# A change to a kernel

A Trainium2 kernel in raw Bass. Each change is traced through the code before it is run; then its result is given, and at the end why.

## The inputs

From the reference program:

~~~python
kernel_name = 'mk_decoder_preln_d2_seqx_r8_70d41b'
~~~

The reference program's inputs, by name, type and shape:

~~~text
x: float32 [64, 128, 128]
ctx_1024: float32 [64, 77, 128]
mask_BxS2_ik0: int32 [64, 77]
L0_attn_w_qkv: float32 [384, 128]
L0_attn_b_qkv: float32 [384]
L0_attn_w_out: float32 [128, 128]
L0_attn_b_out: float32 [128]
L0_xattn_ln_g: float32 [128]
L0_xattn_ln_b: float32 [128]
L0_xattn_Wq: float32 [128, 1024]
L0_xattn_Wkv: float32 [128, 2048]
L0_xattn_Wm: float32 [128, 1024]
L0_xattn_Wo: float32 [1024, 128]
L0_xattn_bo: float32 [128]
L0_ffn_router_w: float32 [8, 128]
L0_ffn_w1: float32 [8, 128, 512]
L0_ffn_b1: float32 [8, 512]
L0_ffn_w2: float32 [8, 512, 128]
L0_ffn_b2: float32 [8, 128]
L1_attn_W1: float32 [128, 512]
L1_attn_b1: float32 [512]
L1_attn_W2: float32 [128, 128]
L1_attn_b2: float32 [128]
L1_attn_gamma: float32 [128]
L1_attn_beta: float32 [128]
L1_xattn_Wq: float32 [128, 128]
L1_xattn_bq: float32 [128]
L1_xattn_Wk: float32 [128, 128]
L1_xattn_bk: float32 [128]
L1_xattn_Wv: float32 [128, 128]
L1_xattn_bv: float32 [128]
L1_xattn_Wo: float32 [128, 128]
L1_xattn_bo: float32 [128]
L1_ffn_w_gate: float32 [352, 128]
L1_ffn_w_up: float32 [352, 128]
L1_ffn_w_down: float32 [128, 352]
~~~

## The kernel

This version passes the check below. Parts that the changes do not touch are left out, as marked.

~~~python
from contextlib import ExitStack
import numpy as np
import concourse.bass as bass
from concourse import mybir
F32 = mybir.dt.float32
BF16 = mybir.dt.bfloat16
I32 = mybir.dt.int32
U32 = mybir.dt.uint32
ALU = mybir.AluOpType
ACT = mybir.ActivationFunctionType
AX = mybir.AxisListType
B, S, D = 64, 128, 128
# ... lines 13 to 17 left out
E, FF = 8, 512
CAP = -(-3 * B * S // (2 * E))
# ... lines 20 to 23 left out
def due(value):
    return not isinstance(value, int) or value > 0
def inside(b):
    return not isinstance(b, int) or 0 <= b < B
class Memory:
# ... lines 29 to 36 left out
    def sbuf(self, name, shape, dt=F32):
        return self.ctx.enter_context(self.nc.sbuf_tensor(f"{self.stage}_{name}", list(shape), dt))
    def psum(self, name, shape, dt=F32):
        return self.ctx.enter_context(self.nc.psum_tensor(f"{self.stage}_{name}", list(shape), dt))
    def sem(self, name):
        self.sems.append(self.nc.alloc_semaphore(f"{self.stage}_{name}"))
        return self.sems[-1]
def over_sequences(eng, step, n=B, head=2, tail=2):
    for b in range(head):
        step(b, b % 2, False)
    with eng.Fori(head // 2, (n - tail) // 2) as j:
        for r in range(2):
            step(2 * j + r, r, False)
    for b in range(n - tail, n):
        step(b, b % 2, b == n - 1)
def load_all(nc, pairs, mem):
    sem = mem.sem("loaded")
# ... lines 54 to 62 left out
    def __init__(self, mem, name="ln"):
        self.stats = mem.sbuf(f"{name}_stats", [128, 2, 6])
        self.mv = mem.sbuf(f"{name}_mean_var", [128, 2, 2])
        self.var_eps = mem.sbuf(f"{name}_var_eps", [128, 2])
        self.rstd = mem.sbuf(f"{name}_rstd", [128, 2])
        self.xn = mem.sbuf(f"{name}_xn", [128, 2, D])
        self.stats_done = mem.sem(f"{name}_stats_done")
        self.moments_done = mem.sem(f"{name}_moments_done")
        self.eps_added = mem.sem(f"{name}_eps_added")
        self.rstd_done = mem.sem(f"{name}_rstd_done")
        self.xn_done = mem.sem(f"{name}_xn_done")
def norm_statistics(dve, ln, x, b, p):
    if due(b - 1):
        dve.wait_ge(ln.xn_done, b - 1)
    dve.bn_stats(ln.stats[:, p], x).then_inc(ln.stats_done, 1)
    dve.wait_ge(ln.stats_done, b + 1)
def norm_moments(dve, ln, p):
    dve.bn_aggr(ln.mv[:, p], ln.stats[:, p]).then_inc(ln.moments_done, 1)
def norm_rsqrt(pool, ln, consts, b, p):
    pool.wait_ge(ln.moments_done, b + 1)
    pool.tensor_tensor(ln.var_eps[:, p:p + 1], ln.mv[:, p, 1:2], consts.eps[:, 0:1], ALU.add)\
        .then_inc(ln.eps_added, 1)
    pool.wait_ge(ln.eps_added, b + 1)
    pool.tensor_tensor(ln.rstd[:, p:p + 1], ln.var_eps[:, p:p + 1], consts.minus_half[:, 0:1], ALU.pow)\
        .then_inc(ln.rstd_done, 1)
def norm_apply(dve, ln, x, b, p):
    dve.wait_ge(ln.rstd_done, b + 1)
    dve.tensor_scalar(ln.xn[:, p], x, ln.mv[:, p, 0:1], ln.rstd[:, p:p + 1], ALU.subtract, ALU.mult)\
        .then_inc(ln.xn_done, 1)
def stage_causal_attention(nc, X, w, consts):
    with ExitStack() as ctx:
        mem = Memory(nc, ctx, "a")
# ... lines 95 to 106 left out
        xT = mem.sbuf("xT", [128, 128])
# ... lines 108 to 122 left out
        pm = mem.psum("pm", [128, 512])
        p_xT, p_v, p_y = pf[:, 0:128], pm[:, 0:128], pm[:, 128:256]
        ready = mem.sem("ready")
        xT_made, xT_copied = mem.sem("xT_made"), mem.sem("xT_copied")
# ... lines 127 to 134 left out
        y_made, y_added, bo_added = mem.sem("y_made"), mem.sem("y_added"), mem.sem("bo_added")
        ln = NormBuffers(mem, "ln")
        with nc.Block() as block:
            @block.tensor
            def _(pe):
                def transpose_x(b, p):
                    pe.wait_ge(ln.xn_done, b + 1)
                    if due(4 * b):
                        pe.wait_ge(turned, 4 * b)
                    pe.transpose(p_xT, ln.xn[:, p], consts.ident[:]).then_inc(xT_made, 1)
# ... lines 145 to 164 left out
                def transposes(b, p, u):
                    n = 4 * b + u
                    if u % 2:
                        pe.wait_ge(pn_odd, 2 * b + u // 2 + 1)
                    else:
                        pe.wait_ge(pn_even, 2 * b + u // 2 + 1)
                    if due(n - 1):
                        pe.wait_ge(prT_made, n - 1)
                    for g in range(NG):
                        last = pe.transpose(tr[:, u % 2, 128 * g:128 * g + 128], pn[:, u % 2, g], consts.ident[:])
                    last.then_inc(tr_made, 1)
# ... lines 176 to 186 left out
                def project_out(b):
                    pe.wait_ge(oT_made, b + 1)
                    pe.wait_ge(vx_made, b + 3 if not isinstance(b, int) else min(b + 3, B))
                    pe.matmul(p_y, oT[:], woT[:], start=True, stop=True).then_inc(y_made, 1)
                def step(b, p, last):
                    first = isinstance(b, int) and b == 0
                    ahead = not isinstance(b, int) or b + 2 < B
# ... lines 194 to 224 left out
            def _(dve):
                def rotate(b, p):
# ... lines 227 to 229 left out
                    for n in range(4):
                        dve.scalar_tensor_tensor(out=turn[:, n], in0=pf[:, 128 * n:128 * n + 128],
                                                 scalar=bias[:, n:n + 1], in1=rope[:, n], op0=ALU.add,
                                                 op1=ALU.mult).then_inc(turned, 1)
# ... lines 234 to 239 left out
                    dve.tensor_tensor(qk[:, p], t[:, :, 0], t[:, :, 1], ALU.add).then_inc(roped, 1)
                def spread_values(b, p):
                    dve.wait_ge(v_made, b + 1)
                    if due(4 * b - 4):
                        dve.wait_ge(pv_made, 4 * b - 4)
                    out = vx[:, p].rearrange("p u (g v d) -> p u v g d", v=NU, d=DH)
                    for u in range(NU):
                        pick = lambda t: t.rearrange("p (g u d) -> p u g d", u=NU, d=DH)[:, u]
                        op = dve.tensor_tensor(out[:, u, u], pick(p_v), pick(bv[:]), ALU.add)
                    op.then_inc(vx_made, 1)
                def lowest(b, u):
                    n = 4 * b + u
                    if due(n - 1):
                        dve.wait_ge(exped, n - 1)
                    dve.wait_ge(scored, n + 1)
                    dve.tensor_reduce(low[:, u % 2], sc[:, u % 2].rearrange("p (g k) -> p g k", g=NG),
                                      AX.X, ALU.min).then_inc(low_found, 1)
# ... lines 257 to 265 left out
                def divide_odd(b, u):
# ... lines 267 to 270 left out
                    dve.tensor_tensor(pn[:, 1, :, 0:128], pr[:, 1],
                                      rec[:, 1].unsqueeze(2).broadcast_to([128, NG, 128]), ALU.mult)\
                        .then_inc(pn_odd, 1)
                def copy_out(b):
                    if due(b):
                        dve.wait_ge(y_made, b)
                    dve.wait_ge(pv_made, 4 * b + 4)
                    dve.tensor_copy(oT[:], po[:, 0:128]).then_inc(oT_made, 1)
                def residual(b):
                    dve.wait_ge(bo_added, b + 1)
# ... lines 281 to 298 stand in the diff
                    divide_odd(b, 3)
                    if inside(b + 1):
                        lowest(b + 1, 1)
                    if inside(b - 1):
                        residual(b - 1)
                    if inside(b + 2):
# ... lines 305 to 310 stand in the diff
                        norm_apply(dve, ln, X[:, b + 3], b + 3, 1 - p)
                    if last:
                        copy_out(b)
                        residual(b)
# ... lines 315 to 317 left out
                for b in (0, 1, 2):
                    norm_statistics(dve, ln, X[:, b], b, b % 2)
                    norm_moments(dve, ln, b % 2)
                    if due(b - 1):
                        dve.wait_ge(xT_made, b - 1)
# ... lines 323 to 332 left out
            def _(act):
                def copy_xT(b):
# ... lines 335 to 338 left out
                    act.wait_ge(xT_made, b + 1)
                    act.activation(xT[:], p_xT, ACT.Copy).then_inc(xT_copied, 1)
# ... lines 341 to 353 left out
                def copy_probs(b, u):
# ... lines 355 to 357 left out
                    act.activation(prT[:, u % 2], tr[:, u % 2].rearrange("p (g k) -> p g k", g=NG),
                                   ACT.Copy).then_inc(prT_made, 1)
                def step(b, p, last):
                    for u in range(NU):
                        if u < 2:
                            exponentials(b, u + 2)
                        elif inside(b + 1):
                            exponentials(b + 1, u - 2)
                        copy_probs(b, u)
                        if u == 1 and inside(b + 2):
                            copy_xT(b + 2)
# ... lines 369 to 374 left out
            def _(pool):
                def spread_keys(b, p, u):
# ... lines 377 to 379 left out
                    pool.tensor_tensor(kx[:, p, u], qk[:, p, 1].unsqueeze(1).broadcast_to([128, NG, 128]),
                                       hsel[:, NG * u:NG * u + NG].unsqueeze(2).broadcast_to([128, NG, 128]),
                                       ALU.mult).then_inc(kx_made, 1)
# ... lines 383 to 390 left out
                def add_bias(b):
                    pool.wait_ge(ln.xn_done, b + 1)
                    pool.tensor_tensor(X[:, b], X[:, b], bo[:], ALU.add).then_inc(bo_added, 1)
# ... lines 394 to 414 left out
def stage_memory_attention(nc, X, w, consts):
    NP = XH // 2
    KN = S + CK
    with ExitStack() as ctx:
        mem = Memory(nc, ctx, "b")
# ... lines 420 to 434 left out
        xT = mem.sbuf("xT", [128, 128])
# ... lines 436 to 450 left out
        pm = mem.psum("pm", [128, 512])
# ... lines 452 to 454 left out
        xT_made, xT_copied = mem.sem("xT_made"), mem.sem("xT_copied")
# ... lines 456 to 461 left out
        y_made, y_added, x_written = mem.sem("y_made"), mem.sem("y_added"), mem.sem("x_written")
        ln = NormBuffers(mem, "ln")
# ... lines 464 to 468 left out
        with nc.Block() as block:
# ... lines 470 to 475 left out
                def step(b, p, last):
                    load(b, p)
# ... lines 478 to 480 left out
                def transpose_x(b, p):
                    pe.wait_ge(ln2.xn_done, b + 1)
                    if due(b - 2):
                        pe.wait_ge(y_added, b - 2)
                    pe.transpose(p_xT, ln2.xn[:, p], consts.ident[:]).then_inc(xT_made, 1)
# ... lines 486 to 519 left out
                def transposes(b, i):
                    n = NP * b + i
                    pe.wait_ge(normed, 2 * n + 2)
                    if due(NP // 2 * b + i // 2):
                        pe.wait_ge(prT_odd if i % 2 else prT_even, NP // 2 * b + i // 2)
                    for h in range(2):
                        for t in range(2):
                            o = 256 * h + 128 * t
                            last = pe.transpose(tr[:, i % 2, o:o + 128], pn[:, i % 2, h, 128 * t:128 * t + 128],
                                                consts.ident[:])
                    last.then_inc(tr_made, 1)
# ... lines 531 to 582 left out
            def _(dve):
                def lowest(b, i):
                    n = NP * b + i
                    if due(n - 1):
                        dve.wait_ge(exped, n - 1)
                    dve.wait_ge(scored, n + 1)
                    dve.tensor_reduce(low[:, i % 2], sc[:, i % 2, 0:2 * KN].rearrange("p (h k) -> p h k", h=2),
                                      AX.X, ALU.min).then_inc(low_found, 1)
# ... lines 591 to 614 left out
                def step(b, p, last):
                    ahead = not isinstance(b, int) or b + 2 < B
# ... lines 617 to 665 left out
            def _(act):
                def copy_xT(b):
                    if due(NC_ * b):
                        act.wait_ge(pj_made, NC_ * b)
                    act.wait_ge(xT_made, b + 1)
                    act.activation(xT[:], p_xT, ACT.Identity, bias=gain[:, 1:2], scale=gain[:, 0:1])\
                        .then_inc(xT_copied, 1)
# ... lines 673 to 712 left out
                def copy_out(b, half):
                    if half == 0:
                        if due(b):
                            act.wait_ge(y_made, b)
                    act.wait_ge(pv_made, NP * b + 4 * half + 4)
                    act.activation(oT[:, 4 * half:4 * half + 4], po[:].rearrange("p (i q) -> p i q", i=4),
                                   ACT.Copy).then_inc(oT_made, 1)
# ... lines 720 to 745 left out
            def _(pool):
                def step(b, p, last):
                    if not isinstance(b, int) or b + 2 < B:
                        norm_rsqrt(pool, ln, consts, b + 2, p)
                        norm_rsqrt(pool, ln2, consts, b + 2, p)
                for b in (0, 1):
                    norm_rsqrt(pool, ln, consts, b, b)
                    norm_rsqrt(pool, ln2, consts, b, b)
                over_sequences(pool, step)
def stage_route(nc, X, w, consts, routed):
    XN, gate, put_slot, get_slot, buf = routed
    EB = E * B
    with ExitStack() as ctx:
        mem = Memory(nc, ctx, "r")
        rwT = mem.sbuf("rwT", [128, E])
        tri = mem.sbuf("tri", [128, 128])
        rank = mem.sbuf("rank", [128, E])
# ... lines 763 to 769 stand in the diff
        top = mem.sbuf("top", [128, B])
        total = mem.sbuf("total", [128, B])
        hit = mem.sbuf("hit", [128, B, E])
        one_hot = mem.sbuf("one_hot", [128, B, E])
        counts = [mem.sbuf("counts0", [128, B + 1, E]), mem.sbuf("counts1", [128, B + 1, E])]
        place = mem.sbuf("place", [128, B, E])
        pos = mem.sbuf("pos", [128, B])
        start = mem.sbuf("start", [128, B])
# ... lines 778 to 784 stand in the diff
        logits_made, logits_copied = mem.sem("logits_made"), mem.sem("logits_copied")
        zeroed, buf_zeroed = mem.sem("zeroed"), mem.sem("buf_zeroed")
# ... lines 787 to 793 stand in the diff
            def _(sp):
                sp.wait_ge(zeroed, 1)
                for n in range(rows.shape[0]):
# ... lines 797 to 816 stand in the diff
                pe.matmul(p_all[:, 0:EB], ones[:], flat, start=True, stop=True)
# ... lines 818 to 861 stand in the diff
                    op.then_inc(routing, 1)
# ... lines 863 to 869 stand in the diff
                chain(dve.tensor_reduce(total[:], hit[:], AX.X, ALU.add))
                chain(dve.tensor_reduce(top[:], hit[:], AX.X, ALU.max))
                chain(dve.tensor_tensor(hit[:], hit[:], wide(top), ALU.is_equal))
                chain(dve.tensor_tensor(hit[:], hit[:], per_expert(rank), ALU.mult))
                chain(dve.reciprocal(total[:], total[:]))
                chain(dve.tensor_tensor(total[:], total[:], top[:], ALU.mult))
# ... lines 876 to 892 left out
                chain(dve.tensor_tensor(hit[:], one_hot[:], per_expert(base), ALU.mult))
                chain(dve.tensor_reduce(start[:], hit[:], AX.X, ALU.add))
                chain(dve.tensor_scalar(kept[:], pos[:], CAP + 0.5, None, ALU.is_lt))
                chain(dve.tensor_tensor(gate[:], total[:], kept[:], ALU.mult))
                chain(dve.tensor_tensor(slot[:], start[:], pos[:], ALU.add))
                chain(dve.tensor_scalar(kept[:], kept[:], -float(1 << 20), float(1 << 20), ALU.mult, ALU.add))
                chain(dve.tensor_tensor(kept[:], kept[:], slot[:], ALU.add))
                chain(dve.tensor_copy(put_slot[:], kept[:]))
                chain(dve.tensor_scalar(pos[:], pos[:], float(CAP), None, ALU.min))
                chain(dve.tensor_tensor(slot[:], start[:], pos[:], ALU.add))
# ... lines 903 to 914 stand in the diff
                    pool.indirect_dma_start(out=buf, out_offset=bass.IndirectOffsetOnAxis(ap=put_slot[:, b:b + 1], axis=0),
                                            in_=XN[:, b], in_offset=None, bounds_check=E * CAP - 1,
                                            oob_is_err=False).then_inc(scattered, 16)
                pool.wait_ge(scattered, 16 * B)
def stage_experts(nc, w, consts, buf, answers):
    T = 4
    G = CAP // (128 * T)
    NF = FF // 128
    with ExitStack() as ctx:
        mem = Memory(nc, ctx, "e")
# ... lines 925 to 927 left out
        b2 = mem.sbuf("b2", [128, 2, 128])
        xr = mem.sbuf("xr", [128, 2, T, 128])
        xT = mem.sbuf("xT", [128, 2, 512])
        hT = mem.sbuf("hT", [128, 2, NF, 512])
        yr = mem.sbuf("yr", [128, 2, T, 128])
        px = mem.psum("px", [128, 2, 512])
        ph = mem.psum("ph", [128, 4, 512])
        py = mem.psum("py", [128, 2, 512])
        w_loaded = [mem.sem("w_loaded0"), mem.sem("w_loaded1")]
        x_loaded = [mem.sem("x_loaded0"), mem.sem("x_loaded1")]
        xT_made, xT_copied = mem.sem("xT_made"), mem.sem("xT_copied")
        h_made, h_done = mem.sem("h_made"), mem.sem("h_done")
        y_made, y_done = mem.sem("y_made"), mem.sem("y_done")
        stored = [mem.sem("stored0"), mem.sem("stored1")]
        N = 2 * G
# ... lines 943 to 948 left out
        with nc.Block() as block:
            @block.sync
            def _(sp):
                def body(j):
                    for r in range(2):
                        e = 2 * j + r
                        if due(N * (j - 1) + G * (r + 1)):
                            sp.wait_ge(y_made, N * (j - 1) + G * (r + 1))
                        if due(N * (j - 1) + G * (r + 1)):
                            sp.wait_ge(y_done, N * (j - 1) + G * (r + 1))
# ... lines 959 to 962 left out
                        sp.dma_start(b2[:, r], w["e_b2"][e].unsqueeze(0).broadcast_to([128, D])).then_inc(w_loaded[r], 16)
                        for g in range(G):
                            k = G * r + g
                            n = N * j + k
                            if due(n - 1):
                                sp.wait_ge(xT_made, n - 1)
# ... lines 969 to 971 left out
                def store(n, ring):
                    sp.wait_ge(y_done, n + 1)
                    sp.dma_start(y_rows[n], yr[:, ring]).then_inc(stored[ring], 16)
                over_pairs(sp, body)
                store(N * E // 2 - 1, 1)
                for s in stored:
                    sp.wait_ge(s, 16 * (E // 2) * G)
            @block.tensor
            def _(pe):
                def transposes(j, k):
                    n = N * j + k
                    if due(16 * (G * j + k // 2 + 1)):
                        pe.wait_ge(x_loaded[k % 2], 16 * (G * j + k // 2 + 1))
                    if due(n - 1):
                        pe.wait_ge(xT_copied, n - 1)
                    for t in range(T):
                        last = pe.transpose(px[:, k % 2, 128 * t:128 * t + 128], xr[:, k % 2, t], consts.ident[:])
                    last.then_inc(xT_made, 1)
                def up(j, k):
# ... lines 991 to 995 left out
                    pe.wait_ge(xT_copied, n + 1)
# ... lines 997 to 1001 left out
                def down(j, k):
                    n = N * j + k
                    r = (k // G) % 2
                    if due(n - 1):
                        pe.wait_ge(y_done, n - 1)
                    pe.wait_ge(h_done, NF * n + NF)
                    for t in range(T):
                        for f in range(NF):
                            last = pe.matmul(py[:, k % 2, 128 * t:128 * t + 128], hT[:, k % 2, f, 128 * t:128 * t + 128],
                                             w2[:, r, f], start=f == 0, stop=f == NF - 1)
                    last.then_inc(y_made, 1)
                def body(j):
# ... lines 1014 to 1021 stand in the diff
                    for k in range(N):
                        n = N * j + k
                        r = k // G
                        if due(n - 1):
                            act.wait_ge(y_made, n - 1)
                        if k % G == 0:
# ... lines 1028 to 1033 left out
                over_pairs(act, body)
            @block.vector
            def _(dve):
                def copy_xT(j, k):
                    if due(NF * (N * j + k - 1)):
# ... lines 1039 to 1055 stand in the diff
        RING = 4
        y = mem.sbuf("y", [128, RING, D])
        fetched = [mem.sem(f"fetched{n}") for n in range(RING)]
        added = mem.sem("added")
        with nc.Block() as block:
# ... lines 1061 to 1070 left out
            def _(dve):
                for b in range(B):
                    dve.wait_ge(fetched[b % RING], 16 * (b // RING + 1))
                    dve.scalar_tensor_tensor(out=X[:, b], in0=y[:, b % RING], scalar=gate[:, b:b + 1],
                                             in1=X[:, b], op0=ALU.mult, op1=ALU.add).then_inc(added, 1)
def stage_moe(nc, X, w, consts):
    with ExitStack() as ctx:
        mem = Memory(nc, ctx, "m")
# ... lines 1079 to 1082 left out
        with ExitStack() as ctx2:
            XN = Memory(nc, ctx2, "m").sbuf("XN", [128, B, D])
# ... lines 1085 to 1087 left out
def stage_silu_attention(nc, X, w, consts):
    with ExitStack() as ctx:
        mem = Memory(nc, ctx, "d")
# ... lines 1091 to 1094 left out
        b2 = mem.sbuf("b2", [128, 128])
# ... lines 1096 to 1100 left out
        xT = mem.sbuf("xT", [128, 2, 128])
# ... lines 1102 to 1114 left out
        pm = mem.psum("pm", [128, 512])
        pz = mem.psum("pz", [128, 512])
        py = mem.psum("py", [128, 512])
# ... lines 1118 to 1120 left out
        xT_made, xT_copied = mem.sem("xT_made"), mem.sem("xT_copied")
# ... lines 1122 to 1128 left out
        y_made, y_added, b2_added = mem.sem("y_made"), mem.sem("y_added"), mem.sem("b2_added")
        ln = NormBuffers(mem, "ln")
        ln2 = NormBuffers(mem, "ln2")
        steps = dict(n=B + 2, head=4, tail=6)
        with nc.Block() as block:
            @block.tensor
            def _(pe):
                def transpose_x(b, p):
                    pe.wait_ge(ln.xn_done, b + 1)
                    if due(b):
                        pe.wait_ge(xT_copied, b)
                    pe.transpose(p_xT, ln.xn[:, p], consts.ident[:]).then_inc(xT_made, 1)
                def project_qk(b, p):
                    if due(2 * b):
                        pe.wait_ge(qk_acted, 2 * b)
                    pe.wait_ge(xT_copied, b + 1)
                    pe.matmul(pqk[:, 0:128], w1[:, 2], xT[:, p], start=True, stop=True)
                    pe.matmul(pqk[:, 128:256], w1[:, 3], xT[:, p], start=True, stop=True).then_inc(qk_made, 1)
                def project_uv(b, p):
                    pe.wait_ge(xT_copied, b + 1)
# ... lines 1149 to 1217 left out
            def _(act):
# ... lines 1219 to 1239 left out
                def spread_values(b, p):
                    act.wait_ge(vb_made, b + 1)
                    if due(4 * b - 4):
                        act.wait_ge(pv_made, 4 * b - 4)
                    o = vx[:, p].rearrange("p u (g v d) -> p u v g d", v=NU, d=DH)
                    i = vb[:].rearrange("p (g u d) -> p u g d", u=NU, d=DH)
                    for u in range(NU):
                        op = act.activation(o[:, u, u], i[:, u], ACT.Silu)
                    op.then_inc(vx_made, 1)
# ... lines 1249 to 1353 left out
            def _(pool):
# ... lines 1355 to 1361 left out
                def add_bias(b):
                    pool.wait_ge(ln.xn_done, b + 1)
                    pool.tensor_tensor(X[:, b], X[:, b], b2[:], ALU.add).then_inc(b2_added, 1)
                def step(b, p, last):
                    if inside(b):
                        add_bias(b)
                    if inside(b + 3):
                        norm_rsqrt(pool, ln, consts, b + 3, 1 - p)
                    if inside(b - 1):
                        norm_rsqrt(pool, ln2, consts, b - 1, 1 - p)
                    if inside(b + 2):
                        for u in range(3):
                            spread_queries(b + 2, p, u)
# ... lines 1375 to 1380 left out
def stage_context_attention(nc, X, w, consts):
    KP = 96
    with ExitStack() as ctx:
        mem = Memory(nc, ctx, "f")
# ... lines 1385 to 1399 left out
        xT = mem.sbuf("xT", [128, 128])
# ... lines 1401 to 1415 left out
        pm = mem.psum("pm", [128, 512])
# ... lines 1417 to 1419 left out
        xT_made, xT_copied = mem.sem("xT_made"), mem.sem("xT_copied")
# ... lines 1421 to 1428 left out
        y_made, y_added, bo_added = mem.sem("y_made"), mem.sem("y_added"), mem.sem("bo_added")
        ln = NormBuffers(mem, "ln")
        with nc.Block() as block:
            @block.sync
            def _(sp):
                def step(b, p, last):
                    if due(b - 1):
                        sp.wait_ge(v_made, b - 1)
                    sp.dma_start(cT[:, p], w["ctxT"][b]).then_inc(c_loaded[p], 16)
                over_sequences(sp, step)
            @block.tensor
            def _(pe):
                def transpose_x(b, p):
                    pe.wait_ge(ln.xn_done, b + 1)
                    if due(2 * b):
                        pe.wait_ge(qk_made, 2 * b)
                    pe.transpose(p_xT, ln.xn[:, p], consts.ident[:]).then_inc(xT_made, 1)
# ... lines 1446 to 1489 left out
                def project_out(b):
                    pe.wait_ge(oT_made, b + 1)
                    pe.wait_ge(vx_made, b + 3 if not isinstance(b, int) else min(b + 3, B))
                    pe.matmul(p_y, oT[:], woT[:], start=True, stop=True).then_inc(y_made, 1)
# ... lines 1494 to 1525 left out
            def _(dve):
                def biases(b, p):
                    if due(4 * b - 4):
                        dve.wait_ge(scored, 4 * b - 4)
                    dve.tensor_scalar(neg[:, p], allowed[:, b], 0.5, -NEG, ALU.is_lt, ALU.mult).then_inc(neg_made, 1)
# ... lines 1531 to 1535 left out
                    dve.tensor_scalar(kT[:, p], pf[:, 128:128 + CK], bias[:, 1:2], None, ALU.add).then_inc(qk_made, 1)
                def spread_values(b, p):
                    dve.wait_ge(v_made, b + 1)
                    if due(4 * b - 4):
                        dve.wait_ge(pv_made, 4 * b - 4)
                    out = vx[0:CK, p].rearrange("p u (g v d) -> p u v g d", v=NU, d=DH)
                    pick = lambda t: t.rearrange("p (g u d) -> p u g d", u=NU, d=DH)
                    for u in range(NU):
                        op = dve.tensor_tensor(out[:, u, u], pick(p_v)[:, u], pick(bv[0:CK])[:, u], ALU.add)
                    op.then_inc(vx_made, 1)
                def lowest(b, u):
                    n = 4 * b + u
                    if due(n - 1):
                        dve.wait_ge(exped, n - 1)
                    dve.wait_ge(scored, n + 1)
                    dve.tensor_reduce(low[:, u % 2], sc[:, u % 2, 0:NG * CK].rearrange("p (g k) -> p g k", g=NG),
                                      AX.X, ALU.min).then_inc(low_found, 1)
# ... lines 1553 to 1561 left out
                def divide_odd(b, u):
# ... lines 1563 to 1566 left out
                    dve.tensor_tensor(pn[:, 1, :, 0:CK], pr[:, 1],
                                      rec[:, 1].unsqueeze(2).broadcast_to([128, NG, CK]), ALU.mult)\
                        .then_inc(pn_odd, 1)
                def copy_out(b):
                    if due(b):
                        dve.wait_ge(y_made, b)
                    dve.wait_ge(pv_made, 4 * b + 4)
                    dve.tensor_scalar(oT[:], po[:, 0:128], valid[:, bass.ds(b, 1)], None, ALU.mult).then_inc(oT_made, 1)
                def residual(b):
                    dve.wait_ge(bo_added, b + 1)
# ... lines 1577 to 1594 stand in the diff
                    divide_odd(b, 3)
                    if inside(b + 1):
                        lowest(b + 1, 1)
                    if inside(b - 1):
# ... lines 1599 to 1601 left out
                    if inside(b + 1):
                        invert(b + 1, 0)
                        lowest(b + 1, 2)
                    if inside(b + 3):
                        dve.wait_ge(xT_made, b + 2)
# ... lines 1607 to 1616 left out
                for b in (0, 1, 2):
                    norm_statistics(dve, ln, X[:, b], b, b % 2)
                    norm_moments(dve, ln, b % 2)
                    if due(b - 1):
                        dve.wait_ge(xT_made, b - 1)
# ... lines 1622 to 1631 left out
            def _(act):
                def copy_xT(b):
                    if due(b):
                        act.wait_ge(proj_made, b)
                    act.wait_ge(xT_made, b + 1)
                    act.activation(xT[:], p_xT, ACT.Copy).then_inc(xT_copied, 1)
# ... lines 1638 to 1650 left out
                def copy_probs(b, u):
# ... lines 1652 to 1654 left out
                    act.activation(prT[0:KP, u % 2], tr[0:KP, u % 2].rearrange("p (g k) -> p g k", g=NG),
                                   ACT.Copy).then_inc(prT_made, 1)
                def step(b, p, last):
                    for u in range(NU):
                        if u < 2:
                            exponentials(b, u + 2)
                        elif inside(b + 1):
                            exponentials(b + 1, u - 2)
                        copy_probs(b, u)
                        if u == 1 and inside(b + 2):
                            copy_xT(b + 2)
# ... lines 1666 to 1672 left out
            def _(pool):
                def spread_keys(b, p, u):
# ... lines 1675 to 1677 left out
                    pool.tensor_tensor(kx[:, p, u], kT[:, p].unsqueeze(1).broadcast_to([128, NG, CK]),
                                       hsel[:, NG * u:NG * u + NG].unsqueeze(2).broadcast_to([128, NG, CK]),
                                       ALU.mult).then_inc(kx_made, 1)
# ... lines 1681 to 1688 left out
                def add_bias(b):
                    pool.wait_ge(ln.xn_done, b + 1)
                    pool.tensor_tensor(X[:, b], X[:, b], bo[:], ALU.add).then_inc(bo_added, 1)
# ... lines 1692 to 1766 left out
def stage_fp4_ffn(nc, X, w, consts):
    TILES = [(0, 128), (128, 128), (256, GI - 256)]
    with ExitStack() as ctx:
        mem = Memory(nc, ctx, "g")
# ... lines 1771 to 1774 left out
        xT = mem.sbuf("xT", [128, 128])
# ... lines 1776 to 1778 left out
        pm = mem.psum("pm", [128, 512])
# ... lines 1780 to 1782 left out
        py = mem.psum("py", [128, 512])
        xT_made, xT_copied = mem.sem("xT_made"), mem.sem("xT_copied")
        gu_made, gated_done, h_done = mem.sem("gu_made"), mem.sem("gated_done"), mem.sem("h_done")
        hT_made, hT_copied = mem.sem("hT_made"), mem.sem("hT_copied")
        y_made, y_added = mem.sem("y_made"), mem.sem("y_added")
        fx, fh = Fp4Buffers(mem, "fx", D), Fp4Buffers(mem, "fh", GI)
        ln = NormBuffers(mem, "ln")
        steps = dict(n=B + 2, head=2, tail=6)
        with nc.Block() as block:
            @block.tensor
            def _(pe):
# ... lines 1794 to 1803 left out
                def down(b, p):
# ... lines 1805 to 1816 left out
                def step(b, p, last):
                    if inside(b + 2):
                        up(b + 2, p)
                    if inside(b - 1):
                        down(b - 1, 1 - p)
# ... lines 1822 to 1843 left out
                def step(b, p, last):
                    if inside(b + 2):
                        copy_xT(b + 2)
                        gate(b + 2, p)
                    if inside(b - 1):
                        copy_hT(b - 1)
# ... lines 1850 to 1895 left out
                def step(b, p, last):
                    if inside(b + 4):
                        norm_rsqrt(pool, ln, consts, b + 4, p)
                    if inside(b + 3):
                        fp4_round(pool, fx, b + 3, 1 - p, xT_made)
                    if inside(b):
                        fp4_round(pool, fh, b, p, hT_made)
# ... lines 1903 to 1907 left out
def fp4_weights(nc, mem, w, wT, wdT, consts, tiles):
# ... lines 1909 to 1913 left out
    made, copied = mem.sem("made"), mem.sem("copied")
# ... lines 1915 to 1952 left out
        self.ident = mem.sbuf("ident", [128, 128])
        self.ident_bf = mem.sbuf("ident_bf", [128, 128], BF16)
        self.eps = mem.sbuf("eps", [128, 1])
        self.set = mem.sem("const_set")
        self.minus_half = mem.sbuf("minus_half", [128, 1])
STAGES = [stage_causal_attention, stage_memory_attention, stage_moe, stage_silu_attention,
          stage_context_attention, stage_fp4_ffn]
def build(nc, w, out):
    with ExitStack() as ctx:
        mem = Memory(nc, ctx, "all")
        w = w | {n: nc.dram_tensor(n, (E * CAP, D), F32, kind="Internal").ap() for n in ("scratch_x", "scratch_y")}
        X = mem.sbuf("X", [128, B, D])
        consts = Consts(mem)
# ... lines 1966 to 1977 left out
        stored = mem.sem("stored")
# ... lines 1979 to 2039 left out
~~~

## The check

Each version is built for the chip and then run in the instruction-level simulator with its race detector on. The run must end, and the outputs must be finite and agree with the reference within bounds. A version can fail by a data race, a semaphore race, a deadlock, NaN or inf, wrong values, a read of memory that it has not written, or a refusal by the build. The simulator fills memory that was never written with NaN and refuses most reads of bytes that still belong to an earlier tile. The race detector takes semaphore waits and drains, with what follows from them, as order. Queue order serves between TensorE's matmuls and transposes, except in the row-tile case below; on another engine it does not order a compute instruction's write after an earlier compute instruction's read, whatever the distance. It also counts as data races, when nothing orders them, two engines on one PSUM bank and 32-partition quadrant, reads included; two matmuls from different row tiles of one tiling mode into one bank and quadrant; and two Pool instructions in which different Q7 cores both read or both write the same 16 partitions, the cores being counted from each operand's start partition. A wait on an engine's compute instruction covers its earlier compute instructions. Most reads of SBUF or PSUM bytes last written under another tensor's name are refused, padding included.

## Change 1, to the kernel above

~~~diff
--- before.py
+++ after.py
@@ -281,18 +281,17 @@
                     dve.wait_ge(y_made, b + 1)
                     dve.tensor_tensor(X[:, b], p_y, X[:, b], ALU.add).then_inc(y_added, 1)
                 def step(b, p, last):
-                    lowest(b, 3)
                     invert(b, 1)
                     divide_odd(b, 1)
+                    lowest(b, 3)
                     if inside(b - 1):
                         copy_out(b - 1)
-                    if inside(b + 1):
-                        spread_values(b + 1, 1 - p)
                     invert(b, 2)
                     if inside(b + 3):
                         norm_statistics(dve, ln, X[:, b + 3], b + 3, 1 - p)
                     if inside(b + 1):
                         lowest(b + 1, 0)
+                        spread_values(b + 1, 1 - p)
                     if inside(b + 3):
                         norm_moments(dve, ln, 1 - p)
                     invert(b, 3)
@@ -305,6 +304,7 @@
                         rotate(b + 2, p)
                     if inside(b + 1):
                         invert(b + 1, 0)
+                    if inside(b + 1):
                         lowest(b + 1, 2)
                     if inside(b + 3):
                         dve.wait_ge(xT_made, b + 2)
@@ -763,7 +763,13 @@
         base = mem.sbuf("base", [128, E])
         load_all(nc, [(rwT[:], w["r_wT"]), (tri[:], w["tri"]), (rank[:], bcast(w["rank"])),
                       (base[:], bcast(w["base"]))], mem)
-        xT = mem.sbuf("xT", [128, 128])
+        NQ = 4
+        stats = mem.sbuf("stats", [128, 2, NQ, 6])
+        mv = mem.sbuf("mean_var", [128, 2, NQ, 2])
+        var_eps = mem.sbuf("var_eps", [128, 2, NQ])
+        rstd = mem.sbuf("rstd", [128, 2, NQ])
+        xn = mem.sbuf("xn", [128, 2, NQ, 128])
+        xT = mem.sbuf("xT", [128, 2, NQ, 128])
         logits = mem.sbuf("logits", [128, B, E])
         zeros = mem.sbuf("zeros", [128, 1024])
         ones = mem.sbuf("ones", [128, 128])
@@ -778,7 +784,7 @@
         kept = mem.sbuf("kept", [128, B])
         slot = mem.sbuf("slot", [128, B])
         pm = mem.psum("pm", [128, 2, 512])
-        pl = mem.psum("pl", [128, 512])
+        pl = mem.psum("pl", [128, 2, 512])
         p_all = mem.psum("p_all", [128, 512])
         p_pos = mem.psum("p_pos", [128, 512])
         xT_made, xT_copied = mem.sem("xT_made"), mem.sem("xT_copied")
@@ -787,7 +793,9 @@
         routing, exped, chosen = mem.sem("routing"), mem.sem("exped"), mem.sem("chosen")
         all_counted, placed, scattered = mem.sem("all_counted"), mem.sem("placed"), mem.sem("scattered")
         slots_made, kept_xn = mem.sem("slots_made"), mem.sem("kept_xn")
-        ln = NormBuffers(mem, "ln")
+        stats_done, moments_done = mem.sem("stats_done"), mem.sem("moments_done")
+        eps_added, rstd_done, xn_done = mem.sem("eps_added"), mem.sem("rstd_done"), mem.sem("xn_done")
+        groups = dict(n=B // NQ)
         rows = buf.rearrange("(n p m) d -> n p (m d)", p=128, m=1024 // D)
         with nc.Block() as block:
             @block.sync
@@ -797,20 +805,24 @@
                     sp.dma_start(rows[n], zeros[:]).then_inc(buf_zeroed, 16)
             @block.tensor
             def _(pe):
-                def transpose_x(b, p):
-                    if due(b - 1):
-                        pe.wait_ge(xT_copied, b - 1)
-                    pe.wait_ge(ln.xn_done, b + 1)
-                    pe.transpose(pm[:, p, 0:128], ln.xn[:, p], consts.ident[:]).then_inc(xT_made, 1)
-                def step(b, p, last):
+                def transposes(g, p):
+                    if due(g - 1):
+                        pe.wait_ge(xT_copied, g - 1)
+                    pe.wait_ge(xn_done, g + 1)
+                    for i in range(NQ):
+                        last = pe.transpose(pm[:, p, 128 * i:128 * i + 128], xn[:, p, i], consts.ident[:])
+                    last.then_inc(xT_made, 1)
+                def step(g, p, last):
                     if not last:
-                        transpose_x(b + 1, 1 - p)
-                    pe.wait_ge(xT_copied, b + 1)
-                    if due(b):
-                        pe.wait_ge(logits_copied, b)
-                    pe.matmul(pl[:, 0:E], xT[:], rwT[:], start=True, stop=True).then_inc(logits_made, 1)
-                transpose_x(0, 0)
-                over_sequences(pe, step)
+                        transposes(g + 1, 1 - p)
+                    pe.wait_ge(xT_copied, g + 1)
+                    if due(g - 1):
+                        pe.wait_ge(logits_copied, g - 1)
+                    for i in range(NQ):
+                        made = pe.matmul(pl[:, p, E * i:E * i + E], xT[:, p, i], rwT[:], start=True, stop=True)
+                    made.then_inc(logits_made, 1)
+                transposes(0, 0)
+                over_sequences(pe, step, **groups)
                 pe.wait_ge(zeroed, 2)
                 pe.wait_ge(chosen, 1)
                 flat = one_hot[:].rearrange("p b e -> p (b e)")
@@ -818,44 +830,62 @@
                 pe.matmul(p_pos[:, 0:EB], tri[:], flat, start=True, stop=True).then_inc(all_counted, 1)
             @block.scalar
             def _(act):
-                def step(b, p, last):
-                    if due(b):
-                        act.wait_ge(logits_made, b)
-                    act.wait_ge(xT_made, b + 1)
-                    act.activation(xT[:], pm[:, p, 0:128], ACT.Copy).then_inc(xT_copied, 1)
-                over_sequences(act, step)
+                def step(g, p, last):
+                    if due(g - 1):
+                        act.wait_ge(logits_made, g - 1)
+                    act.wait_ge(xT_made, g + 1)
+                    act.activation(xT[:, p], pm[:, p].rearrange("p (i t) -> p i t", i=NQ), ACT.Copy)\
+                        .then_inc(xT_copied, 1)
+                over_sequences(act, step, **groups)
                 act.wait_ge(routing, 2)
                 act.activation(hit[:], logits[:], ACT.Exp).then_inc(exped, 1)
             @block.vector
             def _(dve):
-                def step(b, p, last):
-                    ahead = not isinstance(b, int) or b + 2 < B
+                def statistics(g, p):
+                    for i in range(NQ):
+                        op = dve.bn_stats(stats[:, p, i], X[:, NQ * g + i])
+                    op.then_inc(stats_done, 1)
+                    if due(g - 1):
+                        dve.wait_ge(xn_done, g - 1)
+                    dve.wait_ge(stats_done, g + 1)
+                def moments(g, p):
+                    for i in range(NQ):
+                        op = dve.bn_aggr(mv[:, p, i], stats[:, p, i])
+                    op.then_inc(moments_done, 1)
+                def normalise(g, p):
+                    if due(g - 1):
+                        dve.wait_ge(kept_xn, g - 1)
+                    if due(g - 1):
+                        dve.wait_ge(xT_made, g - 1)
+                    dve.wait_ge(rstd_done, g + 1)
+                    for i in range(NQ):
+                        op = dve.tensor_scalar(xn[:, p, i], X[:, NQ * g + i], mv[:, p, i, 0:1],
+                                               rstd[:, p, i:i + 1], ALU.subtract, ALU.mult)
+                    op.then_inc(xn_done, 1)
+                def keep(g, p):
+                    dve.wait_ge(xn_done, g + 1)
+                    dve.tensor_scalar(XN[:, bass.ds(NQ * g, NQ)], xn[:, p], 1.0, None, ALU.mult).then_inc(kept_xn, 1)
+                def step(g, p, last):
+                    ahead = not isinstance(g, int) or g + 2 < B // NQ
                     if ahead:
-                        norm_statistics(dve, ln, X[:, b + 2], b + 2, p)
-                    dve.wait_ge(logits_made, b + 1)
-                    dve.tensor_scalar(logits[:, b], pl[:, 0:E], 0.0, None, ALU.add).then_inc(logits_copied, 1)
+                        statistics(g + 2, p)
+                    if not last:
+                        normalise(g + 1, 1 - p)
                     if ahead:
-                        norm_moments(dve, ln, p)
-                        dve.wait_ge(xT_made, b + 1)
-                        dve.wait_ge(kept_xn, b + 1)
-                        norm_apply(dve, ln, X[:, b + 2], b + 2, p)
+                        moments(g + 2, p)
                     if not last:
-                        keep(b + 1, 1 - p)
-                def keep(b, p):
-                    dve.wait_ge(ln.xn_done, b + 1)
-                    dve.tensor_scalar(XN[:, b], ln.xn[:, p], 1.0, None, ALU.mult).then_inc(kept_xn, 1)
+                        keep(g + 1, 1 - p)
+                    dve.wait_ge(logits_made, g + 1)
+                    dve.tensor_scalar(logits[:, bass.ds(NQ * g, NQ)], pl[:, p, 0:NQ * E].rearrange("p (i e) -> p i e", i=NQ),
+                                      0.0, None, ALU.add).then_inc(logits_copied, 1)
                 dve.memset(zeros[:], 0.0).then_inc(zeroed, 1)
                 dve.memset(ones[:], 1.0).then_inc(zeroed, 1)
-                for b in (0, 1):
-                    norm_statistics(dve, ln, X[:, b], b, b)
-                    norm_moments(dve, ln, b)
-                    if due(b - 1):
-                        dve.wait_ge(xT_made, b - 1)
-                    if due(b - 1):
-                        dve.wait_ge(kept_xn, b - 1)
-                    norm_apply(dve, ln, X[:, b], b, b)
+                for g in (0, 1):
+                    statistics(g, g)
+                    moments(g, g)
+                normalise(0, 0)
                 keep(0, 0)
-                over_sequences(dve, step)
+                over_sequences(dve, step, **groups)
                 done = [0]
                 def chain(op):
                     done[0] += 1
@@ -863,7 +893,7 @@
                     dve.wait_ge(routing, done[0])
                 wide = lambda t: t[:].unsqueeze(2).broadcast_to([128, B, E])
                 per_expert = lambda t: t[:].unsqueeze(1).broadcast_to([128, B, E])
-                dve.wait_ge(logits_copied, B)
+                dve.wait_ge(logits_copied, B // NQ)
                 chain(dve.tensor_reduce(top[:], logits[:], AX.X, ALU.max))
                 chain(dve.tensor_tensor(logits[:], logits[:], wide(top), ALU.subtract))
                 dve.wait_ge(exped, 1)
@@ -903,12 +933,16 @@
                 dve.tensor_copy(get_slot[:], slot[:]).then_inc(slots_made, 1)
             @block.gpsimd
             def _(pool):
-                for b in (0, 1):
-                    norm_rsqrt(pool, ln, consts, b, b)
-                def step(b, p, last):
-                    if not isinstance(b, int) or b + 2 < B:
-                        norm_rsqrt(pool, ln, consts, b + 2, p)
-                over_sequences(pool, step)
+                def step(g, p, last):
+                    if due(g - 1):
+                        pool.wait_ge(xn_done, g - 1)
+                    pool.wait_ge(moments_done, g + 1)
+                    pool.tensor_tensor(var_eps[:, p], mv[:, p, :, 1], consts.eps[:].broadcast_to([128, NQ]), ALU.add)\
+                        .then_inc(eps_added, 1)
+                    pool.wait_ge(eps_added, g + 1)
+                    pool.tensor_tensor(rstd[:, p], var_eps[:, p], consts.minus_half[:].broadcast_to([128, NQ]), ALU.pow)\
+                        .then_inc(rstd_done, 1)
+                over_sequences(pool, step, **groups)
                 pool.wait_ge(slots_made, 1)
                 pool.wait_ge(buf_zeroed, 16 * rows.shape[0])
                 for b in range(B):
@@ -1014,8 +1048,12 @@
                     for k in range(N):
                         transposes(j, k)
                         up(j, k)
-                        down(j, k)
+                        if k > 0:
+                            down(j, k - 1)
+                        elif not (isinstance(j, int) and j == 0):
+                            down(j - 1, N - 1)
                 over_pairs(pe, body)
+                down(E // 2 - 1, N - 1)
             @block.scalar
             def _(act):
                 def body(j):
@@ -1039,17 +1077,23 @@
                         dve.wait_ge(h_made, NF * (N * j + k - 1))
                     dve.wait_ge(xT_made, N * j + k + 1)
                     dve.tensor_copy(xT[:, k % 2], px[:, k % 2]).then_inc(xT_copied, 1)
+                def add_bias(j, k):
+                    n = N * j + k
+                    if due(16 * (G * j + k // 2)):
+                        dve.wait_ge(stored[k % 2], 16 * (G * j + k // 2))
+                    dve.wait_ge(y_made, n + 1)
+                    dve.tensor_tensor(yr[:, k % 2], py[:, k % 2].rearrange("p (t d) -> p t d", t=T),
+                                      b2[:, k // G].unsqueeze(1).broadcast_to([128, T, 128]), ALU.add)\
+                        .then_inc(y_done, 1)
                 def body(j):
                     for k in range(N):
-                        n = N * j + k
                         copy_xT(j, k)
-                        if due(16 * (G * j + k // 2)):
-                            dve.wait_ge(stored[k % 2], 16 * (G * j + k // 2))
-                        dve.wait_ge(y_made, n + 1)
-                        dve.tensor_tensor(yr[:, k % 2], py[:, k % 2].rearrange("p (t d) -> p t d", t=T),
-                                          b2[:, k // G].unsqueeze(1).broadcast_to([128, T, 128]), ALU.add)\
-                            .then_inc(y_done, 1)
+                        if k > 0:
+                            add_bias(j, k - 1)
+                        elif not (isinstance(j, int) and j == 0):
+                            add_bias(j - 1, N - 1)
                 over_pairs(dve, body)
+                add_bias(E // 2 - 1, N - 1)
 def stage_combine(nc, X, consts, gate, get_slot, answers):
     with ExitStack() as ctx:
         mem = Memory(nc, ctx, "c")
@@ -1577,18 +1621,17 @@
                     dve.wait_ge(y_made, b + 1)
                     dve.tensor_tensor(X[:, b], p_y, X[:, b], ALU.add).then_inc(y_added, 1)
                 def step(b, p, last):
-                    lowest(b, 3)
                     invert(b, 1)
                     divide_odd(b, 1)
+                    lowest(b, 3)
                     if inside(b - 1):
                         copy_out(b - 1)
-                    if inside(b + 1):
-                        spread_values(b + 1, 1 - p)
                     invert(b, 2)
                     if inside(b + 3):
                         norm_statistics(dve, ln, X[:, b + 3], b + 3, 1 - p)
                     if inside(b + 1):
                         lowest(b + 1, 0)
+                        spread_values(b + 1, 1 - p)
                     if inside(b + 3):
                         norm_moments(dve, ln, 1 - p)
                     invert(b, 3)
~~~

### Trace

1. Diff, in order.
   - Causal `step` (DVE): `lowest(b, 3)` moves behind `divide_odd(b, 1)`. `spread_values(b + 1)` moves behind `lowest(b + 1, 0)`. One `if` is split. Touches low, sc, rec, pn, vx, and the pm bank that holds p_v and p_y.
   - Route: `NormBuffers` becomes buffers for groups of NQ=4. xT and pl are doubled. The semaphores are new, and `groups` has n=16.
   - Route PE, ACT, DVE and Pool: rewritten per group. The wait becomes `logits_copied, B // NQ`.
   - Experts PE and DVE: `down` and the bias add lag one tile, with a trailing call each.
   - Context `step`: the same two moves as the causal one.

2. Causal: does `invert(b, 1)` lose a wait it got from `lowest(b, 3)`? `lowest(b, 3)` waits exped 4b+2 and scored 4b+4. The body of `invert` is left out. `invert(b, 2)` needs exped 4b+3, yet runs before `lowest(b + 1, 0)`, which is the next to wait on that value. So `invert` must carry its own exped wait in the passing code. For rec[:, 1], `invert(b, 3)` overwrites what `divide_odd(b, 1)` read. The one visible PE wait between is scored 4b+5, and how far that reaches depends on unseen PE order. An own guard is likely but not printed.

3. Does `lowest(b, 3)` placed later starve anyone? `invert(b, 1)` needs `exponentials(b, 1)`, which ACT runs in step b-1 at u=3. `lowest(b, 3)` feeds `exponentials(b, 3)`, at u=1 of ACT step b. `exponentials(b, 2)` and `copy_probs(b, 0)` come before it and need only `lowest(b, 2)`, from the previous DVE step. No cycle shows in the printed lines.

4. `spread_values(b + 1)` moved: data first. It waits v_made b+2, and pv_made 4b before overwriting vx[:, 1-p]. Both waits travel with it. A writer of the pm bank, `project_out(b - 1)`, waits `vx_made` b+2, so p_v is read before p_y is written. No race there.

5. The same wait opens a deadlock question. DVE now blocks in `lowest(b + 1, 0)` on scored 4b+5 before `spread_values(b + 1)`. PE blocks in `project_out(b - 1)` on vx_made b+2. If PE issues `project_out(b - 1)` ahead of the scores of (b+1, 0), the two wait on each other. The PE `step` body is left out in both stages. DVE places `residual(b - 1)`, which needs y_made b, only after `lowest(b + 1, 1)`. That fits a late `project_out` but does not prove it. This stays open as the main doubt. At the last b, `inside(b + 1)` is false and neither call runs.

6. Route, DVE first trips. The prologue gives stats_done 1 and 2, moments_done 1 and 2. `normalise(0, 0)` waits rstd_done 1 and xn_done becomes 1. `keep(0, 0)` makes kept_xn 1. At step 0, `statistics(2, 0)` overwrites stats[:, 0] before any wait of its own. Is the old `bn_aggr` read ordered? rstd_done 1 was waited on, Pool raised it after `moments_done, g + 1` = 1, and that increment sits on the last `bn_aggr`. Ordered through Pool.

7. `statistics(2, 0)` then waits xn_done 1 and stats_done 3. `moments(2, 0)` overwrites mv[:, 0]. Its readers were `normalise(0)`, covered by xn_done 1, and Pool's eps add, covered by rstd_done 1. The Trainium skill says the VectorE drain does not make a same-engine read after write safe. Here each such read has a wait: stats_done before `bn_aggr`, rstd_done before mv is read, xn_done in `keep`.

8. Middle trip g=5, p=1: `statistics(7, 1)` follows rstd_done 6, waited on in step 4. Its xn_done wait is 6. `normalise(6, 0)` overwrites xn[:, 0] after kept_xn 5 and xT_made 5, so `keep(4)` and `transposes(4)` are done. `moments(7, 1)` is covered by xn_done 6. `keep(6, 0)` waits xn_done 7. Pool for group 7 waits xn_done 6 before writing var_eps and rstd. That implies `normalise(5)` ran, hence rstd_done 6, so both earlier reads are finished.

9. Ends: the loop covers g=0,1, then 2 to 13 from Fori(1, 7), then 14 and 15. At 13 the group ahead is 15. At 14 `ahead` is false, and `normalise(15, 1)` and `keep(15, 1)` run. At 15 only the logits copy runs. logits_copied reaches 16 = B // NQ, the value waited on.

10. Route PE and ACT. pm[:, p, 0:512] fp32 fills exactly one bank. `transposes(2, 0)` waits xT_copied 1, so ACT has left bank 0. ACT writes xT[:, p] for group g after logits_made g-1, so the matmuls of g-2 are done. Matmuls of g=2 wait logits_copied 1 before reusing pl bank 0. Four `start=True` matmuls share a bank, but none adds later, and the Trainium skill says such a start clears bits, not data. PSUM is 2+2+1+1 = 6 banks of 8.

11. Route cycles: PE step g needs xn_done g+2 before its matmuls. DVE issues `normalise(g + 1)` in step g ahead of the logits_made wait. That needs Pool group g+1, whose moments were issued a step earlier or in the prologue. No loop of waits. Scatter reads of XN follow slots_made, a later DVE increment that covers every `keep`.

12. Operands: eps[:].broadcast_to([128, 4]) is a free-axis repeat. mv[:, p, :, 1] is [128, 4] with step 2. Both Pool instructions start at partition 0. The activation pair is [128, 4, 128] on both sides. New SBUF is about 7 KiB beside X and XN of 32 KiB each, so no sum is needed.

13. Experts: CAP=1536, G=3, N=6. `down(n-1)` now follows `up(n)`. py[:, k % 2] reuse waits y_done n-1. hT reuse in ACT waits y_made n-1, so `down(n-2)` is done. ph was formerly covered by `down(n-1)` waiting h_done 4n before `up(n)`. That cover is gone, leaving 4(n-1). The loop of `up` is left out. Five hidden lines have room for a per-f h_done wait, but this is not printed.

14. Experts cycles: DVE runs `copy_xT(n)` before `add_bias(n-1)`, so `up(n)` gets xT_copied n+1. For n=6, `add_bias(0, 5)` waits stored[1] at 32, the stores of tiles 1 and 3, both issued. b2[:, 1] and w2[:, 1] are reloaded only after y_done and y_made 6, raised in this trip. SP's store of n-1 must follow the x load of n, since `down(n-1)` now needs tile n. Those lines are left out, though the xT_made wait directly ahead of them fits a load first. The trailing `add_bias(3, 5)` gives y_done 24, which the last store needs.

15. Context: `project_out` and `spread_values` carry the same waits, so it stands or falls with step 5.

16. Weighing: the printed lines hold no fault. The riskiest new access visible is the overwrite of stats[:, 0] in step 0, closed by `dve.wait_ge(rstd_done, g + 1)` in `normalise`. What remains rests on unseen lines: the place of `project_out` and of SP's store of n-1 (deadlock), and the guards in `up` and `invert` (race). A pass is forecast, with deadlock the first alternative.

Verdict before the run: it passes the check (chance of passing: 77 in 100).

### Result

The version passed the check.

## Why change 1 passed

A near version deadlocked:

~~~text
DeadlockException: Deadlock detected!
simulate(): machine quiescent with 12 timeline(s) still parked — deadlock:
  Core 0: PE waits for DVE, DVE waits for PE.
  The program has branches, so an instruction said to be still to come may never run.
  Core 0: PE is stuck at I-5882 (EventSemaphore, just before kernel.py:1034): e_xT_copied (Sem107) is 1 and must be >= 2. DVE I-6574 (TensorCopy, kernel.py:1079) would add 1, but comes 1 instruction after I-6572, where DVE is stuck; 10 more instructions would add to it.
[cut]
~~~

From that version to this one:

~~~diff
--- before.py
+++ after.py
@@ -1078,15 +1078,21 @@
                     dve.wait_ge(xT_made, N * j + k + 1)
                     dve.tensor_copy(xT[:, k % 2], px[:, k % 2]).then_inc(xT_copied, 1)
+                def add_bias(j, k):
+                    n = N * j + k
+                    if due(16 * (G * j + k // 2)):
+                        dve.wait_ge(stored[k % 2], 16 * (G * j + k // 2))
+                    dve.wait_ge(y_made, n + 1)
+                    dve.tensor_tensor(yr[:, k % 2], py[:, k % 2].rearrange("p (t d) -> p t d", t=T),
+                                      b2[:, k // G].unsqueeze(1).broadcast_to([128, T, 128]), ALU.add)\
+                        .then_inc(y_done, 1)
                 def body(j):
                     for k in range(N):
-                        n = N * j + k
                         copy_xT(j, k)
-                        if due(16 * (G * j + k // 2)):
-                            dve.wait_ge(stored[k % 2], 16 * (G * j + k // 2))
-                        dve.wait_ge(y_made, n + 1)
-                        dve.tensor_tensor(yr[:, k % 2], py[:, k % 2].rearrange("p (t d) -> p t d", t=T),
-                                          b2[:, k // G].unsqueeze(1).broadcast_to([128, T, 128]), ALU.add)\
-                            .then_inc(y_done, 1)
+                        if k > 0:
+                            add_bias(j, k - 1)
+                        elif not (isinstance(j, int) and j == 0):
+                            add_bias(j - 1, N - 1)
                 over_pairs(dve, body)
+                add_bias(E // 2 - 1, N - 1)
 def stage_combine(nc, X, consts, gate, get_slot, answers):
     with ExitStack() as ctx:
~~~

The delicate place is the one-tile lag in the experts stage. PE now runs `up(j, k)` before `down(j, k - 1)`, so `y_made` for tile n-1 rises only after `up` of tile n. That `up` first passes `pe.wait_ge(xT_copied, n + 1)`. DVE must therefore issue the copy of tile n before it waits for the product of tile n-1. The order `copy_xT(j, k)`, then `add_bias(j, k - 1)`, does this.

The near version lags PE but keeps the old DVE order. PE stops at `e_xT_copied`, which is 1 and must be >= 2: `up` at n = 1. The TensorCopy I-6574 that would supply it comes after I-6572, where DVE is stuck. The message does not name that semaphore; likely it is `dve.wait_ge(y_made, n + 1)` at n = 0. `down(0, 0)` stands behind PE's blocked `up(0, 1)`, so neither engine moves.

In the earlier passing kernel `down(j, k)` followed `up(j, k)` directly, so `y_made` 1 needed only `xT_copied` 1 and the unlagged DVE order was safe. Here the trailing `down(E // 2 - 1, N - 1)` and `add_bias(E // 2 - 1, N - 1)` finish tile 23, giving 24 increments each. The rule comes from the code: a queue blocked at a wait issues nothing behind it. The message confirms it.

On a chip. No chip run of this version is shown, and a pass in the simulator leaves that open.

The trace in hindsight. The forecast was right. Step 14 decided it: "DVE runs `copy_xT(n)` before `add_bias(n-1)`, so `up(n)` gets xT_copied n+1". Step 16 ranked the stats overwrite as riskiest instead.

Step 2 is false at "The one visible PE wait between is scored 4b+5". Between `divide_odd(b, 1)` and `invert(b, 3)` the new order also shows scored 4b+4, y_made b-1 and pv_made 4b, and v_made b+2.

Step 3 is false at "need only `lowest(b, 2)`": `copy_probs(b, 0)` reads `tr`, which PE fills in `transposes(b, 0)` after waiting `pn_even` 2b+1.

Steps 2, 3, 5, 13, 14 and 15 leaned on left-out lines: `invert`, the PE `step` bodies, `up` and the SP loads and stores. The pass settles those doubts for the simulator: no deadlock from the moved `spread_values`, no race reported on `rec` or `ph`.

To carry over. When one engine's consumer step is delayed by a tile in a software pipeline, check that the engine feeding it issues the next tile's input before it waits on the delayed result, and that both sides drain the last tile.
